# A change to a kernel

A Trainium2 kernel in raw Bass. Each change is traced through the code before it is run; then its result is given, and at the end why.

## The inputs

The reference program's inputs, by name, type and shape:

~~~text
x: float32 [6250, 128]
src: int32 [106250]
dst: int32 [106250]
edge_attr_128: float32 [106250, 128]
edge_attr_16: float32 [106250, 16]
L0_gnn_W1: float32 [256, 512]
L0_gnn_b1: float32 [512]
L0_gnn_W2: float32 [512, 128]
L0_gnn_b2: float32 [128]
L1_gnn_eps: float32 []
L1_gnn_W1: float32 [128, 256]
L1_gnn_b1: float32 [256]
L1_gnn_g1: float32 [256]
L1_gnn_be1: float32 [256]
L1_gnn_W2: float32 [256, 128]
L1_gnn_b2: float32 [128]
L1_gnn_g2: float32 [128]
L1_gnn_be2: float32 [128]
L2_gnn_W1_l: float32 [128, 256]
L2_gnn_W1_r: float32 [128, 256]
L2_gnn_b1: float32 [256]
L2_gnn_W2_l: float32 [256, 128]
L2_gnn_W2_r: float32 [256, 128]
L2_gnn_b2: float32 [128]
L3_gnn_W: float32 [128, 384]
L3_gnn_W_edge: float32 [16, 384]
L3_gnn_att_src: float32 [3, 128]
L3_gnn_att_dst: float32 [3, 128]
L3_gnn_att_edge: float32 [3, 128]
L3_gnn_gat_bias: float32 [384]
L3_gnn_lin_W: float32 [384, 128]
L3_gnn_lin_b: float32 [128]
L3_gnn_ln_g: float32 [128]
L3_gnn_ln_b: float32 [128]
~~~

## The kernel

This version passes the check below. Parts that the changes do not touch are left out, as marked.

~~~python
from contextlib import ExitStack
import concourse.bass as bass
from concourse import mybir
F32 = mybir.dt.float32
I32 = mybir.dt.int32
F16 = mybir.dt.float16
BF16 = mybir.dt.bfloat16
ALU = mybir.AluOpType
ACT = mybir.ActivationFunctionType
AX = mybir.AxisListType
P = 128
CH = 4
HALF = 2
CW = CH // HALF
GE = P * CH
HE = GE // HALF
RING = 4
W = 19
HEADS = 3
NSUM = 1 + 3 * HEADS
# ... lines 21 to 32 left out
def gnn_stack(nc, t, out):
    N = t["x"].shape[0]
    E = t["src"].shape[0]
    H0 = t["L0_gnn_W1"].shape[1] // P
    H1 = t["L1_gnn_W1"].shape[1] // P
    NG = -(-E // (GE * RING)) * RING
    NIT = NG // RING
    EP = NG * GE
    NK = -(-N // W)
    NA = max(N + W, NK * W, -(-N // P) * P)
    TN = 125
    TP = 2
    PN = TN * TP
    NT = N // TN
    NP = N // PN
    EPP = EP // P
    FULL = E // GE
    TAIL = E - FULL * GE - HE
    TAIL_P = TAIL // CW
    NH = NG * HALF
    NE = NG * CH
    NQ = -(-N // P)
    KW = NQ * W
    AH = RING * HALF
    AW = AH * W
    TB = 2
    NS = NIT // TB
    QS = 7
    SL = NQ // QS
# ... lines 62 to 67 left out
    with ctx:
# ... lines 69 to 78 left out
        x1_d = dram("x1_rows", (N, P))
        x2_d = dram("x2_rows", (N, P))
        z_d = dram("z_rows", (N, P))
        q_d = dram("q_rows", (N, P))
        t3_d = dram("x3_rows", (N, ROW3))
        sums_d = dram("node_sums", (NSUM, N))
        adj_d = dram("adjacency", (NIT, P, NQ * AW), F16)
        rcnt_d = dram("rcnt", (N,))
# ... lines 87 to 89 left out
        at_d = dram("attention", (EP, HEADS))
        wl_d = dram("loop_weight", (EP, HEADS))
# ... lines 92 to 98 stand in the diff
        onehot = sb("onehot", [P, RING, CH, W])
        weighted = sb("weighted", [P, RING, CH, HEADS, W])
# ... lines 101 to 112 left out
        key = sb("key", [P, NE + CH])
        row = sb("row", [P, NE + CH])
        meta = sb("meta", [1, NIT, AH], I32)
        missing_i = sb("missing_i", [1, NG + 1], I32)
        base_f = sb("base_f", [1, NH])
        missing_f = sb("missing_f", [1, 1])
        iota_w = sb("iota_w", [P, W])
        iota_x = sb("iota_x", [P, W])
        wrap_x = sb("wrap_x", [P, W])
# ... lines 122 to 129 stand in the diff
            n = 1
# ... lines 131 to 142 stand in the diff
        tmax = sb("tmax", [P, SL])
        pow2 = sb("pow2", [1, 2])
        ident = sb("ident", [P, P])
        ones = sb("ones", [P, P])
        fill_i, mark_i = (wide_f[0:1, (15 + n) * 1024:(15 + n) * 1024 + GE].bitcast(I32) for n in range(2))
        missed = sb("missed", [P, NG])
# ... lines 149 to 151 left out
        rb = sb("rb", [TN, 2, TP, P])
        ub = sb("ub", [TN, 2, TP, P])
# ... lines 154 to 159 stand in the diff
        norm_eps = sb("norm_eps", [P, 1])
        w01 = sb("w01", [P, 2, H0 * P])
# ... lines 162 to 180 left out
        cntB = sb("cntB", [NT, NSUM, TN])
        endB = sb("endB", [NT, TN])
        begB = sb("begB", [NT, TN])
        rcB = sb("rcB", [NT, TN])
# ... lines 185 to 200 left out
        ps = [ctx.enter_context(nc.psum_tensor(f"ps{i}", [P, 512], F32)) for i in range(8)]
# ... lines 202 to 208 left out
        ps_k = [[ps[2 * s + k] for k in range(2)] for s in range(2)]
# ... lines 210 to 216 left out
        w_in = sem("w_in")
# ... lines 218 to 222 left out
        prep_dve = sem("prep_dve")
        rows_loaded = sems("rows_loaded", RING)
        rows_landed = sems("rows_landed", RING)
        idx_ready = sem("idx_ready")
        key_ready = sem("key_ready")
        key_summed = sem("key_summed")
        key_copied = sem("key_copied")
        adj_stored = sems("adj_stored", 2)
        slice_in = sems("slice_in", SL)
# ... lines 232 to 234 left out
        scaled = sem("scaled")
        high_ready = sem("high_ready")
        low_ready = sem("low_ready")
        slice_used = sem("slice_used")
# ... lines 239 to 251 left out
        scores_ready = sem("scores_ready")
# ... lines 253 to 255 left out
        node_sums = sem("node_sums")
# ... lines 257 to 262 left out
        push_zeroed = sem("push_zeroed")
        pushed = sem("pushed")
        sums_out = sem("sums_out")
        sums_in = sem("sums_in")
# ... lines 267 to 274 left out
        node_rc = sem("node_rc")
# ... lines 276 to 289 left out
        class Stage:
# ... lines 291 to 309 left out
            def stored(self, s, n):
                return pair_stored[s], self.stored0[s] + 16 * self.stores * n
        d0 = Stage("d0", "T xT H h Y step done", loads=1, stores=1)
        d1a = Stage("d1a", "T a H h done", loads=1)
        d1b = Stage("d1b", "xT h Y done")
        d1c = Stage("d1c", "xT Y step done", loads=1, stores=1)
# ... lines 316 to 331 stand in the diff
            body(1, 0, 1, True)
            with eng.Fori(1, NP // 2) as u:
                body(2 * u, u, 0, False)
                body(2 * u + 1, u, 1, False)
            body(NP - 1, NP // 2, 0, False)
# ... lines 337 to 346 left out
        KEY_PARTS = ((0, -(-NQ // 2)), (-(-NQ // 2), NQ))
        def slices_in(s, k):
            return 16 * k * (NS + (2 if s == SL - 1 else 1))
# ... lines 350 to 371 left out
        def _(sp):
# ... lines 373 to 436 left out
            sp.wait_ge(scores_ready, 1 + NG)
            missing_groups(x_edges, x_tail)
            def load_rows(s_, a):
                def body(q, u, s, first):
                    if not first:
                        sp.wait_ge(s_.done, q - 1)
                    sp.dma_start(xb[:, s:s + 1, :, :], tiles_of(a, q)).then_inc(pair_landed[s], 16)
                pairs(sp, body)
# ... lines 445 to 466 stand in the diff
                for s in range(SL):
                    full = min((s + 1) * QS * P, N // P * P)
                    to = table[:, s, 0:full - s * QS * P].rearrange("p (q f) -> p q f", f=P)
                    sp.dma_start(to, a[s * QS * P:full, :].rearrange("(q r) f -> r q f", r=P)).then_inc(slice_in[s], 16)
                sp.wait_ge(table_zero, k + 1)
                sp.dma_start(table[0:N % P, SL - 1, (QS - 1) * P:QS * P], a[N // P * P:N, :]).then_inc(slice_in[SL - 1], 16)
                def load_slice(t, s):
                    sp.dma_start(slices[:, s, :, :], batch_pair(t, s)).then_inc(slice_in[s], 16)
                for s in range(SL):
                    sp.wait_ge(low_ready, SL * k + s + 1)
                    load_slice(0, s)
                with sp.Fori(1, NS) as t:
# ... lines 479 to 491 stand in the diff
                    sp.dma_start(group_of(xe_d, g)[:, :, h, :, :], rows[:, i:i + 1, CW * h:CW * (h + 1), 0:P]).then_inc(xe_stored[i], 16)
            for n in range(3):
                sp.wait_ge(d2b.done, NP)
# ... lines 495 to 501 left out
            for i in range(RING):
                sp.wait_ge(xe_stored[i], 16 * HALF * NIT)
                sp.wait_ge(as_stored[i], 16 * NIT)
# ... lines 505 to 522 left out
        def _(pool):
# ... lines 524 to 545 left out
            def stored(s_):
                for s in range(2):
                    pool.wait_ge(*s_.stored(s, (NP + 1 - s) // 2))
# ... lines 549 to 563 left out
            def gather(table, width):
                with pool.Fori(0, NIT):
                    for i in range(RING):
                        pool.wait_ge(idx_ready, pool.snap(idx_next, min_val=1, max_val=1 << 20))
                        pool.reg_add(idx_next, idx_next, 1)
                        for c in range(CH):
                            gather_chunk(i, c, table, width, rows_landed[i])
                pool.reg_add(idx_next, idx_next, RING)
# ... lines 572 to 605 left out
            def split(u, s):
                whole = one_ae[:, :, :, 1:1 + HEADS].rearrange("p i c h -> p (i c) h")
                part = [parts[:, s, :, 1 + HEADS * n:1 + HEADS * (n + 1)] for n in range(3)]
                if isinstance(u, int):
                    pool.wait_ge(scores_ready, 1 + RING * (u + 1))
                else:
                    pool.wait_ge(scores_ready, pool.snap(scored, min_val=1, max_val=1 + NG))
# ... lines 613 to 624 left out
            with pool.Fori(0, NIT // 2 - 1) as k:
                for s in range(2):
                    onehots_b()
# ... lines 628 to 634 stand in the diff
            store_rows(d2a, [(yb, z_d, P), (zb, q_d, P)])
            missing_groups(z_d)
            pool.wait_ge(push_zeroed, 16 * 2 * HEADS)
            for q in range(NP):
                pool.wait_ge(d2b.done, q + 1)
# ... lines 640 to 659 left out
        def _(act):
            def load(dst, src):
                w_loads.up()
                act.dma_start(dst, src).then_inc(w_in, 16)
# ... lines 664 to 670 left out
            def load_ea(g, i):
                act.dma_start(slot_of(ea[:, i, :, :]), group_of(ea16[0:FULL * GE, :], g)).then_inc(ea_landed[i], 16)
            def load_ea_tail(i, n):
                act.dma_start(ea[:, i, 0:CW, :], ea16[FULL * GE:FULL * GE + HE, :].rearrange("(p c) k -> p c k", c=CW)
                              ).then_inc(ea_tail, 16)
                act.wait_ge(ea_tail, 16 * n)
                act.dma_start(ea[0:TAIL_P, i, CW:CH, :], ea16[E - TAIL:E, :].rearrange("(p c) k -> p c k", c=CW)
                              ).then_inc(ea_landed[i], 16)
            for i in range(RING):
                load_ea(i, i)
            with nc.allow_non_contiguous_dma(reason="biases by feature"):
# ... lines 682 to 690 left out
                for at, name, n in ((b11, "L1_gnn_b1", H1), (g11, "L1_gnn_g1", H1), (e11, "L1_gnn_be1", H1),
                                    (b12, "L1_gnn_b2", 1), (g12, "L1_gnn_g2", 1), (e12, "L1_gnn_be2", 1),
                                    (b21, "L2_gnn_b1", H1), (gatb, "L3_gnn_gat_bias", HEADS)):
                    load_col(at, t[name], n)
                load(eps1, t["L1_gnn_eps"].to_broadcast([P, 1]))
                load(w21[:, 0, :], t["L2_gnn_W1_l"])
# ... lines 697 to 723 stand in the diff
            def relu_rows(s_, n_h, bias, use_slot, before=None):
                def body(q, u, s, first):
                    act.wait_ge(s_.T, q + 1)
                    act.activation(xT[:, s, :], ps_t[s], ACT.Copy).then_inc(s_.xT, 1)
# ... lines 728 to 731 left out
                    for m in range(n_h):
                        act.wait_ge(s_.H, n_h * q + m + 1)
                        act.activation(hT[:, s, m, :], ps_h[2 * s + m if use_slot else m], ACT.Relu,
# ... lines 735 to 737 left out
            def deviations0(q, s):
# ... lines 739 to 764 stand in the diff
                    act.activation(blk(wide[:, m, :], q), ps_h[2 * s + m], ACT.Identity,
                                   bias=col[:, b11 + m:b11 + m + 1]).then_inc(d1a.h, 1)
            pairs(act, hidden1)
            def norm1(q, u, s, first):
                if not first:
                    act.wait_ge(d1b.Y, q - 1)
                for m in range(H1):
                    act.activation(hT[:, s, m, :], blk(wide[:, m, :], q), ACT.Relu, bias=bns[:, m, 1:2],
                                   scale=bns[:, m, 0:1]).then_inc(d1b.h, 1)
# ... lines 774 to 779 left out
            def norm2(q, u, s, first):
                if not first:
                    act.wait_ge(d1c.Y, q - 1)
                act.activation(xT[:, s, :], blk(wide[:, 0, :], q), ACT.Identity, bias=bns[:, H1, 1:2],
                               scale=bns[:, H1, 0:1]).then_inc(d1c.xT, 1)
# ... lines 785 to 787 left out
            act.activation(bns[:, H1, 1:2], bns[:, H1, 1:2], ACT.Sqrt, bias=norm_eps[:, :]).then_inc(bn_root, 1)
# ... lines 789 to 803 stand in the diff
                act.activation(xT[:, s, :], ps_t[s], ACT.Copy).then_inc(d2b.xT, 1)
            pairs(act, x3T)
            for i in range(RING):
                load_ea(i, i)
# ... lines 808 to 843 left out
        def _(pe):
# ... lines 845 to 852 left out
            for n in range(2):
                pe.wait_ge(prep_dve, n + 1)
# ... lines 855 to 859 left out
            pe.wait_ge(prep_dve, 3)
            pe.matmul(ps_m[:, 0:NH], ones[0:1, 0:P], base_f[:, :], start=True, stop=True).then_inc(prep_pe, 1)
            pe.wait_ge(prep_dve, 4)
            pe.matmul(ps[6][0:1, 0:NG], ones[:, 0:1], missed[:, :], start=True, stop=True).then_inc(prep_pe, 1)
            pe.wait_ge(prep_dve, 5)
            pe.matmul(ps_m[:, 0:HEADS * EF], ones[0:EF, 0:P], we_d[:, :, :].rearrange("k h e -> k (h e)"),
                      start=True, stop=True).then_inc(prep_pe, 1)
            pe.wait_ge(prep_dve, 6)
            pe.wait_ge(dst_ready, 1)
            def sums(a, sums_too=False, weigh=False, adjacency=False):
                width = HEADS * W if weigh else W
                def half(ha, n, h):
                    pe.wait_ge(key_ready, ha + 1)
# ... lines 873 to 879 stand in the diff
                    for i in range(RING):
                        g = RING * u + i
                        if adjacency:
                            for h in range(HALF):
                                half(HALF * g + h, (HALF * i + h) % 4, h)
                        if weigh:
                            pe.wait_ge(weighted_ready, g + 1)
                        else:
                            pe.wait_ge(onehot_ready, ONEHOTS(a) + g + 1)
                        if sums_too:
                            pe.wait_ge(parts_ready, 5 * (u + 1))
                            pe.wait_ge(onehot_b_ready, g + 1)
                        pe.wait_ge(*arrived(a, i, u))
                        pe.wait_ge(psum_free, HALF * (SUMMED(a) + g + 1))
                        for h in range(HALF):
                            for c in range(CW):
                                n = CW * h + c
                                operand = weighted[:, i, n, :, :].rearrange("p h w -> p (h w)") if weigh else onehot[:, i, n, :]
                                mm = pe.matmul(ps_a[i][:, width * h:width * (h + 1)], packed[i][:, n, :], operand,
                                               start=(c == 0), stop=(c == CW - 1))
                            if sums_too:
                                for c in range(CW):
                                    n = CW * h + c
                                    mm = pe.matmul(ps_n[i][:, W * h:W * (h + 1)], parts[:, s, CH * i + n, :], onehot_b[:, i, n, :],
                                                   start=(c == 0), stop=(c == CW - 1))
                        mm.then_inc(group_summed, 1)
                steps = 2 if sums_too else 1
                with pe.Fori(0, NIT // steps) as k:
                    for s in range(steps):
                        iteration(steps * k + s, s)
                pe.wait_ge(psum_free, FREED(a + 1))
                if adjacency:
                    pe.wait_ge(key_copied, 2 + NH)
# ... lines 913 to 940 left out
            def dense(k):
                pe.wait_ge(low_ready, SL * (k + 1))
                def dense_step(t, b, first):
                    if not first:
                        pe.wait_ge(win_added, TB * AH * (NS * k + t - 1))
                    for s in range(SL):
                        pe.wait_ge(slice_in[s], slices_in(s, k) + (32 if s == SL - 1 else 16) + 16 * (t + 1))
                        for q in range(QS):
                            for part in range(2):
                                mm = pe.matmul(ps_d[b], high_low[:, part, QS * s + q, :], slices[:, s, :, AW * q:AW * (q + 1)],
                                               start=(s == 0 and q == 0 and part == 0),
                                               stop=(s == SL - 1 and q == QS - 1 and part == 1))
                        mm.then_inc(slice_used, 1)
                for b in range(2):
                    dense_step(b, b, True)
                with pe.Fori(1, NS // 2) as v:
                    for b in range(2):
                        dense_step(2 * v + b, b, False)
                pe.wait_ge(win_added, TB * AH * NS * (k + 1))
            def transpose_rows(s_, q, u, s):
                pe.wait_ge(*s_.landed(s, u))
# ... lines 962 to 968 stand in the diff
                transpose_rows(d0, q, u, s)
                pe.wait_ge(d0.xT, q + 1)
                for m in range(H0):
                    if not (first and s == 0):
                        pe.wait_ge(d0.h, H0 * (q - 1) + m + 1)
                    pe.matmul(ps_h[m], w01[:, 0, m * P:(m + 1) * P], blk(wide[:, 2, :], q), start=True, stop=False)
                    pe.matmul(ps_h[m], w01[:, 1, m * P:(m + 1) * P], xT[:, s, :], start=False, stop=True).then_inc(d0.H, 1)
                pe.wait_ge(d0.h, H0 * (q + 1))
                if not first:
                    pe.wait_ge(d0.done, q - 1)
# ... lines 979 to 982 left out
                mm.then_inc(d0.Y, 1)
            pairs(pe, layer0)
            pe.wait_ge(d0.done, NP)
# ... lines 986 to 988 left out
            pe.wait_ge(prep_dve, 7)
            for h in range(HEADS):
                mm = pe.matmul(ps[6][:, h * P:(h + 1) * P], w3T[:, h, :], lin[:, h, :], start=True, stop=True)
            mm.then_inc(prep_pe, 1)
            for h in range(HEADS):
                mm = pe.matmul(ps_m[0:1, 256:256 + P], col[:, gatb + h:gatb + h + 1], lin[:, h, :],
# ... lines 995 to 1001 stand in the diff
                pe.wait_ge(d1a.a, q + 1)
                if not first:
                    pe.wait_ge(d1a.h, H1 * (q - 1))
                for m in range(H1):
                    pe.matmul(ps_h[2 * s + m], w11[:, m * P:(m + 1) * P], aT[:, s, 0, :], start=True, stop=True).then_inc(d1a.H, 1)
# ... lines 1007 to 1015 left out
            def layer1c(q, u, s, first):
                pe.wait_ge(d1c.xT, q + 1)
                if not first:
                    pe.wait_ge(d1c.done, q - 1)
                for k in range(TP):
                    mm = pe.transpose(ps_y[s][:, k, :], xT[:, s, TN * k:TN * (k + 1)], ident[:, :])
                mm.then_inc(d1c.Y, 1)
# ... lines 1023 to 1025 left out
            pe.wait_ge(node_dve, 2)
            for n, a in enumerate((begB[:, :], endB[:, :], *(meanB[:, h, :] for h in range(HEADS)))):
# ... lines 1028 to 1034 stand in the diff
                pe.wait_ge(d2a.xT, q + 1)
                pe.wait_ge(d2a.a, q + 1)
# ... lines 1037 to 1042 left out
                if not first:
                    pe.wait_ge(d2a.done, q - 1)
                for k in range(TP):
                    to = ps_z[s][:, k, :, :].rearrange("p k f -> p (k f)")
                    for m in range(H1):
                        pe.matmul(to, hT[:, s, m, TN * k:TN * (k + 1)], w22[:, m, :, :].rearrange("p k f -> p (k f)"),
                                  start=(m == 0), stop=False)
                    mm = pe.matmul(to, ones[0:1, 0:TN], row2[:, 1:3, :].rearrange("p k f -> p (k f)"), start=False, stop=True)
                mm.then_inc(d2a.Y, 1)
# ... lines 1052 to 1058 stand in the diff
                if not first:
                    pe.wait_ge(d2b.done, q - 1)
# ... lines 1061 to 1099 left out
        def _(v):
# ... lines 1101 to 1177 left out
            def scores(k, u):
# ... lines 1179 to 1182 left out
                for i in range(RING):
                    v.wait_ge(ea_landed[i], 16 * (NIT * k + u + 1))
                    v.tensor_tensor(prod[:, i, :, :, :], ea[:, i, :, :].unsqueeze(2).to_broadcast([P, CH, HEADS, EF]),
                                    we_b[:, :, :].unsqueeze(1).to_broadcast([P, CH, HEADS, EF]), ALU.mult).then_inc(prod_ready, 1)
                for i in range(RING):
                    v.wait_ge(prod_ready, n + i + 1)
                    v.tensor_reduce(one_ae[:, i, :, 1:1 + HEADS], prod[:, i, :, :, :], AX.X, ALU.add).then_inc(scores_ready, 1)
            def sources(g, i):
                v.tensor_copy(idx[:, i, :], src_i[:, bass.ds(CH * g, CH)]).then_inc(idx_ready, 1)
            def sums(a, sums_too=False, weigh=False, adjacency=False):
                def make(g, i):
                    v.tensor_tensor(onehot[:, i, :, :],
                                    dst_rel[:, bass.ds(CH * g, CH)].unsqueeze(2).to_broadcast([P, CH, W]),
                                    iota_w[:, :].unsqueeze(1).to_broadcast([P, CH, W]), ALU.is_equal).then_inc(onehot_ready, 1)
                def keys(g, i):
                    for h in range(HALF):
                        n = (HALF * i + h) % 4
                        v.wait_ge(key_summed, HALF * g + h + 1)
# ... lines 1201 to 1207 stand in the diff
                    v.wait_ge(att_landed[i], 16 * (u + 1))
                    v.tensor_tensor(weighted[:, i, :, :, :],
                                    onehot[:, i, :, :].unsqueeze(2).to_broadcast([P, CH, HEADS, W]),
                                    att[:, i, :, :].unsqueeze(3).to_broadcast([P, CH, HEADS, W]),
                                    ALU.mult).then_inc(weighted_ready, 1)
                v.memset(wide[:, :, :] if weigh else wide[:, 2, :], 0.0).then_inc(dve_step, step.up())
                if sums_too:
                    v.memset(nsum, 0.0).then_inc(dve_step, step.up())
                    scores(0, 0)
# ... lines 1217 to 1225 stand in the diff
                v.wait_ge(dve_step, step.n)
                def iteration(u, last):
                    v.reg_load(regs[0:AH], meta_f[0:1, bass.ds(AH * u, AH)])
                    bases = [v.snap(r, min_val=0, max_val=N - 1) for r in regs[0:AH]]
                    for i in range(RING):
# ... lines 1231 to 1237 left out
                        for h in range(HALF):
                            at = bass.ds(bases[HALF * i + h], W)
                            v.wait_ge(psum_free, FREED(a) + HALF * g + h)
                            if sums_too:
                                v.tensor_tensor(nsum[:, at], nsum[:, at], ps_n[i][:, W * h:W * (h + 1)], ALU.add)
                            if weigh:
                                acc = wide[:, :, at]
                                part = ps_a[i][:, HEADS * W * h:HEADS * W * (h + 1)].rearrange("p (h w) -> p h w", w=W)
                            else:
                                acc = wide[:, 2, at]
                                part = ps_a[i][:, W * h:W * (h + 1)]
# ... lines 1249 to 1256 stand in the diff
                v.wait_ge(psum_free, FREED(a + 1))
            def missing_groups(loaded=0, sums_too=False, weigh=False):
                v.reg_load(miss, missing_i[0:1, NG:NG + 1])
                with v.If(v.snap(miss, min_val=0, max_val=EP) > 0):
                    with v.Fori(0, NG) as g:
                        v.reg_load(miss, missing_i[0:1, bass.ds(g, 1)])
                        with v.If(v.snap(miss, min_val=0, max_val=GE) > 0):
# ... lines 1264 to 1276 left out
                            with v.Fori(0, NK) as k:
# ... lines 1278 to 1302 left out
                                acc = wide[:, :, bass.ds(W * k, W)] if weigh else wide[:, 2, bass.ds(W * k, W)]
                                frm = ps_x.rearrange("p (h w) -> p h w", w=W) if weigh else ps_x[:, 0:W]
                                v.tensor_tensor(acc, acc, frm, ALU.add).then_inc(x_added, 1)
                                v.wait_ge(x_added, n)
# ... lines 1307 to 1317 stand in the diff
                v.tensor_reduce(scale[:, 0:1], tmax[:, :], AX.X, ALU.max).then_inc(dve_step, step.up())
                v.wait_ge(dve_step, step.n)
                v.tensor_copy(tmax[:, 0:1], scale[:, 0:1]).then_inc(table_max, 1)
# ... lines 1321 to 1329 left out
                v.wait_ge(dve_step, step.n)
                v.reciprocal(pow2[:, 0:1], pow2[:, 1:2]).then_inc(table_max, 1)
# ... lines 1332 to 1338 stand in the diff
                                           table[:, s, 0:QS * P], scale[:, 0:1],
                                           high_low[:, 0, QS * s:QS * (s + 1), :].rearrange("p q f -> p (q f)"),
                                           ALU.mult, ALU.subtract).then_inc(low_ready, 1)
                v.memset(wide[:, 2, :], 0.0).then_inc(dve_step, step.up())
                v.wait_ge(dve_step, step.n)
                def add_step(t, b, first):
                    v.reg_load(regs, meta_f[0:1, bass.ds(TB * AH * t, TB * AH)])
                    bases = [v.snap(r, min_val=0, max_val=N - 1) for r in regs]
                    v.wait_ge(slice_used, SL * (NS * k + t + 1))
                    for n in range(TB * AH):
                        before = TB * AH * (NS * k + t) + n
                        if not (first and b == 0 and n == 0 and k == 0):
                            v.wait_ge(win_added, before)
                        acc = wide[:, 2, bass.ds(bases[n], W)]
                        v.scalar_tensor_tensor(acc, ps_d[b][:, W * n:W * (n + 1)], scale[:, 1:2], acc, ALU.mult, ALU.add
                                               ).then_inc(win_added, 1)
                for b in range(2):
                    add_step(b, b, True)
                with v.Fori(1, NS // 2) as t:
                    for b in range(2):
                        add_step(2 * t + b, b, False)
                v.wait_ge(win_added, TB * AH * NS * (k + 1))
            def layer_norm(s_, s, n, r, o, last):
# ... lines 1362 to 1369 left out
                v.wait_ge(s_.step, n + 5)
                for k in range(TP):
# ... lines 1372 to 1378 stand in the diff
                n = 6 * q
                v.wait_ge(d0.Y, q + 1)
                v.tensor_tensor(rb[:, s, :, :], ps_y[s], xb[:, s, :, :], ALU.add).then_inc(d0.step, 1)
                v.wait_ge(d0.step, n + 1)
                if not first:
                    v.wait_ge(*d0.stored(s, u))
# ... lines 1385 to 1391 stand in the diff
                v.tensor_tensor(part[n], w3[:, :, :].rearrange("p h c -> p (h c)"),
                                att_b[:, n, :, :].rearrange("p h c -> p (h c)"), ALU.mult).then_inc(dve_step, step.up())
# ... lines 1394 to 1399 left out
            v.tensor_copy(w3T[:, :, :], ps[6][:, 0:hw].rearrange("p (h c) -> p h c", c=P)).then_inc(prep_dve, 1)
            v.wait_ge(prep_pe, 7)
            v.tensor_copy(fused3[:, :, :], ps[6][:, 0:hw].rearrange("p (h c) -> p h c", c=P)).then_inc(prep_dve, 1)
# ... lines 1403 to 1409 stand in the diff
                for m in range(H1):
                    op = v.bn_stats(bn1[:, m, bass.ds(q, 1), :], blk(wide[:, m, :], q))
                op.then_inc(d1a.done, 1)
            def layer1(q, u, s, first):
                v.wait_ge(d1a.T, q + 1)
                if not first:
                    v.wait_ge(d1a.H, H1 * (q - 1))
                v.scalar_tensor_tensor(aT[:, s, 0, :], ps_t[s], eps1, blk(wide[:, 2, :], q), ALU.mult, ALU.add
                                       ).then_inc(d1a.a, 1)
# ... lines 1419 to 1422 left out
            v.wait_ge(d1a.done, NP)
            def norm(lo, hi, frm, g, e):
                for m in range(lo, hi):
                    v.bn_aggr(bnm[:, m, :], frm[m - lo]).then_inc(dve_step, step.up())
                v.wait_ge(dve_step, step.n)
                v.tensor_copy(bns[:, lo:hi, 1], bnm[:, lo:hi, 1]).then_inc(bn_var, 1)
# ... lines 1429 to 1467 left out
            v.reciprocal(rcB[:, :], rcB[:, :]).then_inc(node_rc, 1)
            v.wait_ge(node_rc, 1)
            v.tensor_tensor(meanB[:, :, :], cntB[:, 1:1 + HEADS, :], rcB[:, :].unsqueeze(1).to_broadcast([NT, HEADS, TN]),
                            ALU.mult).then_inc(dve_step, step.up())
            v.tensor_scalar(begB[:, :], cnt, 0.0, float(4 * EP), ALU.is_equal, ALU.mult).then_inc(dve_step, step.up())
# ... lines 1473 to 1481 left out
            v.tensor_copy(beg_i[:, :], ps_m[0:TN, 64:64 + NT])
            v.tensor_copy(end_i[:, :], ps_m[0:TN, 64 + NT:64 + 2 * NT])
# ... lines 1484 to 1493 stand in the diff
                v.tensor_tensor(aT[:, s, 0, :], blk(wide[:, 2, :], q), blk(rcnt, q), ALU.mult).then_inc(s_.a, 1)
            def rest2(q, u, s, first):
                v.wait_ge(d2a.Y, q + 1)
                if not first:
                    v.wait_ge(*d2a.stored(s, u))
                v.tensor_copy(yb[:, s, :, 0:P], ps_z[s][:, :, 0, :])
                v.tensor_tensor(zb[:, s, :, :], ps_z[s][:, :, 1, :], xb[:, s, :, :], ALU.add).then_inc(d2a.done, 1)
            def layer2(q, u, s, first):
                if not first:
                    v.wait_ge(d2a.H, H1 * (q - 1))
# ... lines 1504 to 1512 stand in the diff
                v.wait_ge(d2b.H, q + 1)
                pj = push[:, bass.ds(TP * q, TP), :]
                v.tensor_copy(yb[:, s, :, P:P + HEADS], ps_v[s][:, :, 0:HEADS])
                v.tensor_copy(pj[:, :, 0:HEADS], ps_v[s][:, :, HEADS:2 * HEADS])
                v.tensor_tensor(psum6[:, s, :, :], ps_v[s][:, :, 0:HEADS], amean[:, bass.ds(TP * q, TP), :], ALU.add
# ... lines 1518 to 1521 left out
                v.scalar_tensor_tensor(pj[:, :, HEADS:2 * HEADS], psum6[:, s, :, :], SLOPE, psum6[:, s, :, :],
                                       ALU.mult, ALU.max).then_inc(d2b.done, 1)
            def layer2b(q, u, s, first):
# ... lines 1525 to 1532 left out
                if not first:
                    v.wait_ge(*d2b.stored(s, u))
                layer_norm(d2b, s, n + 1, rb, yb, d2b.h)
                scores2(q, u, s)
# ... lines 1537 to 1543 stand in the diff
                                ).then_inc(asum_ready, 1)
                if not (first and i == 0):
                    v.wait_ge(xe_stored[(i - 1) % RING], 16 * HALF * (u + (1 if i > 0 else 0)))
                    sources(g - 1 + RING, (i - 1) % RING)
# ... lines 1548 to 1702 left out
~~~

## The check

Each version is built for the chip and then run in the instruction-level simulator with its race detector on. The run must end, and the outputs must be finite and agree with the reference within bounds. A version can fail by a data race, a semaphore race, a deadlock, NaN or inf, wrong values, a read of memory that it has not written, or a refusal by the build. The simulator fills memory that was never written with NaN and refuses most reads of bytes that still belong to an earlier tile.

## Change 1, to the kernel above

~~~diff
--- before.py
+++ after.py
@@ -92,7 +92,7 @@
         wide = sb("wide", [P, 3, NA])
         wide_f = wide[:, :, :].rearrange("p a n -> p (a n)")
         rcnt = wide[:, 1, 0:N]
-        nsum = wide[0:NSUM, 0, :]
+        nsum = wide[0:NSUM, 1, :]
         rows = sb("rows", [P, RING, CH, ROW3])
         packed = [rows[:, i, :, :].rearrange("p c f -> p (c f)")[:, 0:CH * P].rearrange("p (c f) -> p c f", f=P)
                   for i in range(RING)]
@@ -122,8 +122,6 @@
         onehot_x = sb("onehot_x", [P, CH, W])
         weighted_x = sb("weighted_x", [P, CH, HEADS, W])
         iota_k = sb("iota_k", [P, KW], F16)
-        part_a = [wide_f[:, s * (NQ * AW // 2):(s + 1) * (NQ * AW // 2)].bitcast(F16).rearrange("p (q w) -> p q w", w=AW)
-                  for s in range(2)]
         slices = sb("slices", [P, SL, TB, QS * AW], F16)
         slices_f = slices[:, :, :, :].rearrange("p s t w -> p (s t w)").bitcast(F32)
         def early(at, *shape):
@@ -131,12 +129,15 @@
             for size in shape[1:]:
                 n *= size
             return slices_f[0:shape[0], at:at + n]
-        zeros = early(0, P, EPP)
+        zeros = early(SL * TB * QS * AW // 2 - EPP, P, EPP)
         att_b = early(EPP, P, 2, HEADS, P).rearrange("p (n h c) -> p n h c", n=2, c=P)
         w3, lin, w3T, we, ae_b = (early(EPP + (2 + n) * HEADS * P, EF if n > 2 else P, HEADS, P).rearrange("p (h c) -> p h c", c=P)
                                   for n in range(5))
-        key_1h = early(0, P, 2, CW, KW).bitcast(F16).rearrange("p (n c k) -> p n c k", c=CW, k=KW)
-        row_1h = early(2 * CW * KW, P, 2, CW, P).bitcast(F16).rearrange("p (n c k) -> p n c k", c=CW, k=P)
+        row_1h = early(0, P, 2, CW, P).bitcast(F16).rearrange("p (n c k) -> p n c k", c=CW, k=P)
+        key_1h = 2 * CW * P
+        part_a = [a.bitcast(F16).rearrange("p (q w) -> p q w", w=AW)
+                  for a in (wide_f[:, 0:NQ * AW // 2], early(key_1h + CW * KW, P, NQ * AW // 2))]
+        key_1h = early(key_1h, P, CW, KW)
         table = slices[:, :, :, :].rearrange("p s t w -> p s (t w)").bitcast(F32)
         high_low = wide[:, 0, 0:NQ * P].bitcast(F16).rearrange("p (k q f) -> p k q f", k=2, f=P)
         scale = sb("scale", [P, 2])
@@ -154,6 +155,9 @@
         xT = sb("xT", [P, 2, PN])
         aT = sb("aT", [P, 2, 3, PN])
         hT = sb("hT", [P, 2, H0, PN])
+        hT_f = hT[:, :, :, :].rearrange("p s m n -> p (s m n)")
+        key_1h = [a[:, n * CW * KW // 2:(n + 1) * CW * KW // 2].bitcast(F16).rearrange("p (c k) -> p c k", k=KW)
+                  for a in (key_1h, hT_f) for n in range(2)]
         st = sb("st", [TN, 2, TP, 6])
         mv = sb("mv", [TN, 2, TP, 2])
         rstd = sb("rstd", [TN, 2, TP])
@@ -316,16 +320,13 @@
         d2a = Stage("d2a", "T xT a H h Y done", loads=1, stores=2)
         d2b = Stage("d2b", "T xT a H h Y step done", loads=1, stores=1)
         d3 = Stage("d3", "T xT a Y step done", loads=1, stores=1)
-        L0, G1, C3 = range(3)
+        L0, C3 = range(2)
         LEAD = 3
         SUMMED = lambda a: a * NG
         ONEHOTS = lambda a: a * (NG + LEAD)
         FREED = lambda a: HALF * (RING + a * NG)
-        LANDED = lambda k: 16 * NIT * CH * k
-        IDX = lambda k: k * (RING + NG)
+        SCALED = (1, 1, 2)
         def arrived(a, i, u):
-            if a == G1:
-                return rows_landed[i], LANDED(0) + 16 * CH * (u + 1)
             return rows_loaded[i], 16 * ((NIT if a == C3 else 0) + u + 1)
         def pairs(eng, body):
             body(0, 0, 0, True)
@@ -445,22 +446,6 @@
             def stored(s_):
                 for s in range(2):
                     sp.wait_ge(*s_.stored(s, (NP + 1 - s) // 2))
-            sp.wait_ge(node_sums, 1)
-            sp.dma_start(sums_d, nsum[:, 0:N]).then_inc(sums_out, 16)
-            sp.wait_ge(sums_out, 16)
-            sp.dma_start(cntB[:, :, :], sums_d.rearrange("k (j p) -> j k p", p=TN)).then_inc(sums_in, 16)
-            load_rows(d0, t["x"])
-            sp.wait_ge(d0.done, NP)
-            stored(d0)
-            load_rows(d1a, x1_d)
-            sp.wait_ge(d1a.done, NP)
-            load_rows(d1c, x1_d)
-            sp.wait_ge(node_rc, 1)
-            sp.dma_start(rcnt_d.rearrange("(j p) -> j p", p=TN), rcB[:, :]).then_inc(sums_out, 16)
-            sp.wait_ge(sums_out, 32)
-            sp.wait_ge(d1c.done, NP)
-            sp.dma_start(rcnt, rcnt_d.unsqueeze(0).to_broadcast([P, N])).then_inc(sums_in, 16)
-            stored(d1c)
             def load_dense(k, a):
                 if k > 0:
                     sp.wait_ge(slice_used, SL * NS * k)
@@ -479,13 +464,32 @@
                     for s in range(SL):
                         sp.wait_ge(slice_used, SL * (NS * k + t - 1) + s + 1)
                         load_slice(t, s)
+            sp.wait_ge(node_sums, 1)
+            sp.dma_start(sums_d, nsum[:, 0:N]).then_inc(sums_out, 16)
+            sp.wait_ge(sums_out, 16)
+            sp.dma_start(cntB[:, :, :], sums_d.rearrange("k (j p) -> j k p", p=TN)).then_inc(sums_in, 16)
+            load_rows(d0, t["x"])
+            sp.wait_ge(d0.done, NP)
+            stored(d0)
             for n in range(2):
                 sp.wait_ge(adj_stored[n], 16 * NIT // 2)
-            load_dense(0, x2_d)
+            sp.wait_ge(prep_dve, 9)
+            sp.wait_ge(push_zeroed, 16 * 2 * HEADS)
+            load_dense(0, x1_d)
+            load_rows(d1a, x1_d)
+            sp.wait_ge(d1a.done, NP)
+            load_rows(d1c, x1_d)
+            sp.wait_ge(node_rc, 1)
+            sp.dma_start(rcnt_d.rearrange("(j p) -> j p", p=TN), rcB[:, :]).then_inc(sums_out, 16)
+            sp.wait_ge(sums_out, 32)
+            sp.wait_ge(d1c.done, NP)
+            sp.dma_start(rcnt, rcnt_d.unsqueeze(0).to_broadcast([P, N])).then_inc(sums_in, 16)
+            stored(d1c)
+            load_dense(1, x2_d)
             load_rows(d2a, x2_d)
             sp.wait_ge(d2a.done, NP)
             stored(d2a)
-            load_dense(1, z_d)
+            load_dense(2, z_d)
             load_rows(d2b, q_d)
             def store_xe(g, i):
                 for h in range(HALF):
@@ -628,7 +632,6 @@
                     split(2 * k + 2 + s, s)
             onehots_b(NIT - 1)
             store_rows(d0, [(yb, x1_d, P)])
-            gather(x1_d, P)
             missing_groups(x1_d)
             store_rows(d1c, [(yb, x2_d, P)])
             missing_groups(x2_d)
@@ -697,27 +700,47 @@
                 load(w21[:, 1, :], t["L2_gnn_W1_r"])
                 load(w22[:, :, 0, :], t["L2_gnn_W2_l"].rearrange("(k p) m -> p k m", p=P))
                 load(w22[:, :, 1, :], t["L2_gnn_W2_r"].rearrange("(k p) m -> p k m", p=P))
-                load(w3[:, :, :].rearrange("p h c -> p (h c)"), t["L3_gnn_W"])
-                load(lin[:, :, :], t["L3_gnn_lin_W"].rearrange("(h p) m -> p h m", p=P))
-                for n, name in enumerate(("L3_gnn_att_src", "L3_gnn_att_dst")):
-                    load(att_b[:, n, :, :].rearrange("p h c -> p (h c)"),
-                         t[name].rearrange("h c -> (h c)").unsqueeze(0).to_broadcast([P, HEADS * P]))
                 for n, name in enumerate(("L3_gnn_ln_g", "L3_gnn_ln_b")):
                     load(ln_gb[:, n, :], t[name].unsqueeze(0).to_broadcast([TN, P]))
             for k in range(2 * HEADS):
                 act.dma_start(push_d.rearrange("(p j) h -> p (j h)", p=P)[:, k * EPP:(k + 1) * EPP], zeros
                               ).then_inc(push_zeroed, 16)
-            with act.Fori(0, NIT - 2) as u:
+            def next_edges(u):
                 for i in range(RING):
                     act.wait_ge(scores_ready, 1 + RING * u + i + 1)
-                    load_ea(RING * (u + 1) + i, i)
-            for i in range(RING):
-                g = NG - RING + i
-                act.wait_ge(scores_ready, 1 + g - RING + 1)
-                if g < FULL:
-                    load_ea(g, i)
-                else:
-                    load_ea_tail(i, 1)
+                    if isinstance(u, int) and RING * (u + 1) + i == FULL:
+                        load_ea_tail(i, 1)
+                    else:
+                        load_ea(RING * (u + 1) + i, i)
+            def copy_batch(u, v, s, first):
+                if not first:
+                    act.wait_ge(adj_stored[s], 16 * v)
+                for n in range(AH):
+                    act.wait_ge(key_summed, 4 + AH * u + n + 1)
+                    for k, (lo, hi) in enumerate(KEY_PARTS):
+                        op = act.activation(part_a[s][:, lo:hi, W * n:W * (n + 1)],
+                                            ps_k[n % 2][k][:, 0:(hi - lo) * W].rearrange("p (q w) -> p q w", w=W), ACT.Copy)
+                    op.then_inc(key_copied, 1)
+                act.wait_ge(key_copied, 2 + AH * (u + 1))
+                act.dma_start(adj_d[bass.ds(u, 1), :, :].rearrange("b r w -> r b w"),
+                              part_a[s].rearrange("p q w -> p (q w)").unsqueeze(1)).then_inc(adj_stored[s], 16)
+            for n in range(2):
+                next_edges(n)
+                copy_batch(n, 0, n, True)
+            with act.Fori(1, NIT // 2 - 1) as v:
+                for n in range(2):
+                    next_edges(2 * v + n)
+                    copy_batch(2 * v + n, v, n, False)
+            next_edges(NIT - 2)
+            for n in range(2):
+                copy_batch(NIT - 2 + n, NIT // 2 - 1, n, False)
+            for n in range(2):
+                act.wait_ge(adj_stored[n], 16 * NIT // 2)
+            load(w3[:, :, :].rearrange("p h c -> p (h c)"), t["L3_gnn_W"])
+            load(lin[:, :, :], t["L3_gnn_lin_W"].rearrange("(h p) m -> p h m", p=P))
+            for n, name in enumerate(("L3_gnn_att_src", "L3_gnn_att_dst")):
+                load(att_b[:, n, :, :].rearrange("p h c -> p (h c)"),
+                     t[name].rearrange("h c -> (h c)").unsqueeze(0).to_broadcast([P, HEADS * P]))
             def deviations(s_, s, steps):
                 act.wait_ge(s_.step, steps)
                 act.activation(rstd[:, s, :], mv[:, s, :, 1], ACT.Sqrt, bias=norm_eps[0:TN, :]).then_inc(root, 1)
@@ -739,26 +762,14 @@
                 deviations(d0, s, 6 * q + 5)
             pairs(act, relu_rows(d0, H0, b01, False, deviations0))
             deviations0(NP - 1, 0)
-            def copy_batch(u, v, s, first):
-                if not first:
-                    act.wait_ge(adj_stored[s], 16 * v)
-                for n in range(AH):
-                    act.wait_ge(key_summed, 4 + AH * u + n + 1)
-                    for k, (lo, hi) in enumerate(KEY_PARTS):
-                        op = act.activation(part_a[s][:, lo:hi, W * n:W * (n + 1)],
-                                            ps_k[n % 2][k][:, 0:(hi - lo) * W].rearrange("p (q w) -> p q w", w=W), ACT.Copy)
-                    op.then_inc(key_copied, 1)
-                act.wait_ge(key_copied, 2 + AH * (u + 1))
-                act.dma_start(adj_d[bass.ds(u, 1), :, :].rearrange("b r w -> r b w"),
-                              part_a[s].rearrange("p q w -> p (q w)").unsqueeze(1)).then_inc(adj_stored[s], 16)
+            def high_parts(k):
+                act.wait_ge(scaled, SCALED[k])
+                for s in range(SL):
+                    act.wait_ge(slice_in[s], slices_in(s, k) + (32 if s == SL - 1 else 16))
+                    act.activation(high_low[:, 0, QS * s:QS * (s + 1), :].rearrange("p q f -> p (q f)"), table[:, s, 0:QS * P],
+                                   ACT.Copy, scale=scale[:, 0:1]).then_inc(high_ready, 1)
             act.wait_ge(sums_out, 16)
-            for n in range(2):
-                copy_batch(n, 0, n, True)
-            with act.Fori(1, NIT // 2) as v:
-                for n in range(2):
-                    copy_batch(2 * v + n, v, n, False)
-            for n in range(2):
-                act.wait_ge(adj_stored[n], 16 * NIT // 2)
+            high_parts(0)
             def hidden1(q, u, s, first):
                 for m in range(H1):
                     act.wait_ge(d1a.H, H1 * q + m + 1)
@@ -789,15 +800,9 @@
             act.wait_ge(bn_ready, 2)
             pairs(act, norm2)
             deviations1(NP - 1, 0)
-            def high_parts(k):
-                act.wait_ge(scaled, k + 1)
-                for s in range(SL):
-                    act.wait_ge(slice_in[s], slices_in(s, k) + (32 if s == SL - 1 else 16))
-                    act.activation(high_low[:, 0, QS * s:QS * (s + 1), :].rearrange("p q f -> p (q f)"), table[:, s, 0:QS * P],
-                                   ACT.Copy, scale=scale[:, 0:1]).then_inc(high_ready, 1)
-            high_parts(0)
+            high_parts(1)
             pairs(act, relu_rows(d2a, H1, b21, True))
-            high_parts(1)
+            high_parts(2)
             def x3T(q, u, s, first):
                 deviations(d2b, s, 8 * q + 5)
                 act.wait_ge(d2b.T, q + 1)
@@ -873,7 +878,7 @@
                     pe.wait_ge(key_copied, ha + 1)
                     for k, (lo, hi) in enumerate(KEY_PARTS):
                         for c in range(CW):
-                            mm = pe.matmul(ps_k[h][k][:, 0:(hi - lo) * W], row_1h[:, n, c, :], key_1h[:, n, c, lo * W:hi * W],
+                            mm = pe.matmul(ps_k[h][k][:, 0:(hi - lo) * W], row_1h[:, n, c, :], key_1h[n][:, c, lo * W:hi * W],
                                            start=(c == 0), stop=(c == CW - 1))
                     mm.then_inc(key_summed, 1)
                 def iteration(u, s):
@@ -962,7 +967,7 @@
                 for k in range(TP):
                     mm = pe.transpose(ps_t[s][:, TN * k:TN * (k + 1)], xb[:, s, k, :], ident[0:TN, 0:TN])
                 mm.then_inc(s_.T, 1)
-            sums(L0, sums_too=True)
+            sums(L0, sums_too=True, adjacency=True)
             missing_groups(loaded=True, sums_too=True)
             pe.wait_ge(w_in, 16 * w_loads.n)
             def layer0(q, u, s, first):
@@ -995,7 +1000,7 @@
                                start=(h == 0), stop=(h == HEADS - 1))
             mm.then_inc(prep_pe, 1)
             pe.wait_ge(prep_dve, 9)
-            sums(G1, adjacency=True)
+            dense(0)
             missing_groups()
             def layer1(q, u, s, first):
                 transpose_rows(d1a, q, u, s)
@@ -1028,7 +1033,7 @@
                 mm = pe.transpose(ps_m[0:TN, 64 + n * NT:64 + (n + 1) * NT], a, ident[0:NT, 0:NT])
             mm.then_inc(node_pe, 1)
             pe.wait_ge(node_dve, 3)
-            dense(0)
+            dense(1)
             missing_groups()
             def layer2(q, u, s, first):
                 transpose_rows(d2a, q, u, s)
@@ -1052,7 +1057,7 @@
             pairs(pe, layer2)
             pe.wait_ge(d2a.done, NP)
             scale_products()
-            dense(1)
+            dense(2)
             missing_groups()
             def layer2b(q, u, s, first):
                 pe.wait_ge(d2b.a, q + 1)
@@ -1201,7 +1206,7 @@
                         for c in range(CW):
                             at = CH * g + CW * h + c
                             v.tensor_scalar(row_1h[:, n, c, :], iota_k[:, 0:P], row[:, bass.ds(at, 1)], None, ALU.is_equal)
-                            op = v.tensor_scalar(key_1h[:, n, c, :], iota_k[:, :], key[:, bass.ds(at, 1)], None, ALU.is_equal)
+                            op = v.tensor_scalar(key_1h[n][:, c, :], iota_k[:, :], key[:, bass.ds(at, 1)], None, ALU.is_equal)
                         op.then_inc(key_ready, 1)
                 def weights(g, u, i):
                     v.wait_ge(onehot_ready, ONEHOTS(a) + g + 1)
@@ -1217,9 +1222,6 @@
                 for g in range(LEAD):
                     make(g, g)
                 if adjacency:
-                    for g in range(RING):
-                        sources(g, g)
-                    v.wait_ge(push_zeroed, 16 * 2 * HEADS)
                     keys(0, 0)
                 if weigh:
                     weights(0, 0, 0)
@@ -1249,8 +1251,6 @@
                             v.tensor_tensor(acc, acc, part, ALU.add).then_inc(psum_free, 1)
                         if sums_too and i == 0 and not last:
                             scores(0, u + 1)
-                        if adjacency:
-                            sources(g + RING, i)
                 with v.Fori(0, NIT - 1) as u:
                     iteration(u, False)
                 iteration(NIT - 1, True)
@@ -1307,11 +1307,12 @@
                             if loaded:
                                 v.memset(x_mark[:, :], 0.0).then_inc(x_done, 1)
             def table_parts(k):
-                v.wait_ge(slice_used, SL * NS * k) if k else None
+                if k:
+                    v.wait_ge(slice_used, SL * NS * k)
                 v.memset(table[:, SL - 1, (QS - 1) * P:QS * P], 0.0).then_inc(table_zero, 1)
             def scale_parts():
                 for s in range(SL):
-                    v.wait_ge(slice_in[s], slices_in(s, 1) + (32 if s == SL - 1 else 16))
+                    v.wait_ge(slice_in[s], slices_in(s, 2) + (32 if s == SL - 1 else 16))
                     v.tensor_reduce(tmax[:, s:s + 1], table[:, s, 0:QS * P], AX.X, ALU.max, apply_absolute_value=True
                                     ).then_inc(dve_step, step.up())
                 v.wait_ge(dve_step, step.n)
@@ -1332,7 +1333,7 @@
                 v.wait_ge(scale_pe, 2)
                 v.tensor_copy(scale[:, :], ps_m[:, P:P + 2]).then_inc(scaled, 1)
             def dense(k):
-                v.wait_ge(scaled, k + 1)
+                v.wait_ge(scaled, SCALED[k])
                 for s in range(SL):
                     v.wait_ge(high_ready, SL * k + s + 1)
                     v.scalar_tensor_tensor(high_low[:, 1, QS * s:QS * (s + 1), :].rearrange("p q f -> p (q f)"),
@@ -1372,7 +1373,7 @@
                     op = v.tensor_scalar(o[:, s, k, 0:P], r[:, s, k, :], mv[:, s, k, 0:1], rstd[:, s, k:k + 1],
                                          ALU.subtract, ALU.mult)
                 op.then_inc(last, 1)
-            sums(L0, sums_too=True)
+            sums(L0, sums_too=True, adjacency=True)
             missing_groups(loaded=4, sums_too=True)
             v.memset(x_mark[:, :], 0.0).then_inc(node_sums, 1)
             def layer0(q, u, s, first):
@@ -1385,7 +1386,6 @@
                 layer_norm(d0, s, n + 1, rb, yb, d0.done)
             pairs(v, layer0)
             v.wait_ge(w_in, 16 * w_loads.n)
-            hT_f = hT[:, 0, :, :].rearrange("p m n -> p (m n)")
             hw = HEADS * P
             part = [hT_f[:, 0:hw], hT_f[:, hw:2 * hw]]
             for n in range(2):
@@ -1403,7 +1403,11 @@
             v.wait_ge(prep_pe, 8)
             v.tensor_tensor(row2[:, 3, :], row2[:, 3, :], ps_m[0:1, 256:256 + P], ALU.add).then_inc(prep_dve, 1)
             v.wait_ge(prep_dve, 9)
-            sums(G1, adjacency=True)
+            v.wait_ge(push_zeroed, 16 * 2 * HEADS)
+            table_parts(0)
+            v.memset(scale[:, 0:1], 2.0 ** 10)
+            v.memset(scale[:, 1:2], 2.0 ** -10).then_inc(scaled, 1)
+            dense(0)
             missing_groups()
             def stats1(q):
                 v.wait_ge(d1a.h, H1 * (q + 1))
@@ -1484,10 +1488,8 @@
             v.tensor_copy(amean[:, :, :], ps_m[0:TN, 64 + 2 * NT:64 + (2 + HEADS) * NT].rearrange("p (h j) -> p j h", h=HEADS)
                           ).then_inc(node_dve, 1)
             v.wait_ge(node_dve, 3)
-            table_parts(0)
-            v.memset(scale[:, 0:1], 2.0 ** 10)
-            v.memset(scale[:, 1:2], 2.0 ** -10).then_inc(scaled, 1)
-            dense(0)
+            table_parts(1)
+            dense(1)
             missing_groups()
             v.wait_ge(sums_in, 32)
             def mean(s_, q, s):
@@ -1504,9 +1506,9 @@
                 mean(d2a, q, s)
                 rest2(q, u, s, first)
             pairs(v, layer2)
-            table_parts(1)
+            table_parts(2)
             scale_parts()
-            dense(1)
+            dense(2)
             missing_groups()
             def scores2(q, u, s):
                 n = 8 * q + 6
@@ -1537,7 +1539,7 @@
             pairs(v, layer2b)
             def edge_scores(g, u, i, first):
                 v.wait_ge(scores_ready, 1 + NG + g + 1)
-                v.wait_ge(rows_landed[i], LANDED(1) + 16 * CH * (u + 1))
+                v.wait_ge(rows_landed[i], 16 * CH * (u + 1))
                 if not first:
                     v.wait_ge(as_stored[i], 16 * u)
                 v.tensor_tensor(asum[:, i, :, :], rows[:, i, :, P:P + HEADS], one_ae[:, i, :, 1:1 + HEADS], ALU.add
~~~

### Trace

1. Hunks in order.
 - `nsum` moves from plane 0 to plane 1 of `wide`. `part_a`, `zeros`, `row_1h` and `key_1h` are re-placed; `key_1h` becomes a list of four views, two in `slices` and two in `hT`.
 - `G1`, `LANDED` and `IDX` go; `SCALED` comes.
 - sp: `load_dense` runs three times, first on `x1_d`. Pool: `gather(x1_d, P)` goes.
 - act: edge loads are interleaved with `copy_batch`; the `w3`, `lin` and `att_b` loads come after it; there are three `high_parts`.
 - pe and v: adjacency joins L0, G1 becomes `dense(0)`, and later denses are renumbered. `sources` leaves `sums`, and `edge_scores` waits on a smaller count.

2. Sizes. `AH`=8, `AW`=152. `ps_k` must hold (hi-lo)*19 words in 512, so NQ ≤ 52. NQ is a multiple of 7, and `pairs` needs NP odd. N=6250 with NQ=49 fits (NP=25, SL=7, KW=931); it is taken as the example. `slices_f` then holds 7*2*7*152/2 = 7448 words, and NA=6272.

3. New map of `slices_f`: `row_1h` is 0..512. `key_1h` starts at 2*CW*P=512, length CW*KW=1862, to 2374. `part_a[1]` is 2374..6098 (49*76=3724). `zeros` begins at 7448-EPP. Does it meet `part_a[1]`? `ps_m[:, 0:NH]` is one bank, so NH ≤ 512, NG ≤ 256 and EPP=4*NG ≤ 1024. The start is at least 6424, so they are disjoint. The dropped `push_zeroed` wait before `keys(0, 0)` is therefore not needed there.

4. The four keys: each view is CW*KW//2=931 words, or 1862 f16 values, which is (c k) with k=931. `hT_f` needs 1862 words; `part` already took 768 words from one half of `hT` (H0*250), so H0 ≥ 4 and 2000 words exist. `key_1h` is an int when `part_a` uses it, then a tile, then the list; each use matches its stage. Can `hT` be overwritten early? ACT writes it only after `d0.H`, which PE posts after its adjacency matmuls, and the Trainium skill's tensor engine page states that matmuls complete in program order. Closed.

5. `wide`: `part_a[0]` takes words 0..3724 of plane 0, below 6272. `nsum` is in plane 1 and the sums in plane 2. ACT writes plane 1 first in `hidden1`, after `act.wait_ge(sums_out, 16)`. `rcnt` comes later, after `d1c.done`. No overlap in time.

6. `att_b`, `w3` and `lin` lie at EPP and above, over the keys and `part_a[1]`. Their loads follow `act.wait_ge(adj_stored[n], 16 * NIT // 2)`, and the last copy has waited for `key_summed` 4+NH, so PE has read every key. PE and v wait for all of `w_in` before use; PE does so after L0, so no cycle arises. `we` and `ae_b` belong to preparation, and `prep_dve` 6 precedes the L0 matmuls.

7. Could the ACT interleaving deadlock? Order: `next_edges(0)`, `copy_batch(0)`, `next_edges(1)`, and so on.
 - v runs `scores(0, 0)` before its loop, so `next_edges(0)` passes. In iteration 0 after group 0, v runs `scores(0, 1)`, which needs `ea_landed` 32, already issued.
 - In iteration 1, `scores(0, 2)` needs `next_edges(1)`, which stands behind `copy_batch(0)`, which needs `key_summed` 5..12. v has seen group 4 summed, so PE has made those halves.
 - PE half 10 needs `key_copied` 11, the first copy of batch 1, behind `next_edges(1)`, which needs only the scores of iteration 1. Those are done after group 0.
 - The middle repeats this. At the end `next_edges(NIT-2)` loads the last groups, then two copies run with no edge load. `RING*(u+1)+i == FULL` takes the tail in an int call; the old code loaded the tail in the same place.
 The chain closes.

8. Store counts: slot s gets one store at first, one per v in 1..NIT/2-2, and one last: NIT/2, or 16*NIT/2 in total. The last call waits 16*(NIT/2-1) before rewriting its half. Correct.

9. PSUM: `ps_k` is banks 0 to 3. L0 also writes `ps_a[i]` and `ps_n[i]`. The old G1 held `ps_a` together with `ps_k`, so `ps_a` is clear of it. Is `ps_n` clear? Its definition lies in omitted lines 202 to 208. `psum_free` and `group_summed` guard `ps_a[i]` and `ps_n[i]` as one unit, so sharing a bank between those two would be safe; the printed lines show no collision with `ps_k`. Open on unseen lines. Before layer 0, `pe.wait_ge(key_copied, 2 + NH)` holds PE until ACT has read `ps_k`.

10. `dense(0)`: sp waits for `d0.done`, stored rows, `adj_stored`, `prep_dve` 9 and `push_zeroed` before writing the table. `prep_dve` 9 follows `prep_pe` 8, so `lin`, `w3T` and `att_b` have been read. v waits for `push_zeroed` before its table memset, which covers words 7152..7280 inside `zeros`. `table_zero` 1, 2, 3 match k+1. `slices_in(s, k)` and `slice_used` are linear in k, and `scale_parts` now uses index 2.

11. `high_parts(1)`: `SCALED[1]`=1 is met long before. Is plane 0 free? The table load of k=1 follows `d1c.done` NP and `slice_used` SL*NS, and ACT waits for `slice_in` from it, so both `norm2` and PE's `dense(0)` reads are past. For k=2, `scaled` reaches 2 through `scale_parts`. In `dense(0)`, `hidden1` overwrites plane 0 only after `d1a.H`, issued behind `dense(0)` on PE.

12. Values: x1 is `(r - mean) * rstd` over 128 features, so |x1| ≤ about 11.3, and times 2^10 about 11,600, inside f16. The high and low parts keep the precision used for x2, and the adjacency counts are the same ones.

13. Removed gather: `rows_landed` now rises only in the last gather, so 16*CH*(u+1) is right. C3 is 1, and `SUMMED`, `ONEHOTS` and `FREED` count two passes. `IDX` has no printed use; the gather runs on register `idx_next`.

14. Weighing: every printed reuse is ordered. The riskiest new access is the `w3` and `att_b` load over `part_a[1]` and the keys, closed by the `adj_stored` waits; the residual doubt is the bank of `ps_n`. The forecast is that the version passes.

Verdict before the run: it passes the check (chance of passing: 76 in 100).

### Result

The version failed with a data race.

~~~text
RaceCondition: Single-core race (core 0)
WRITE(slices) without proper synchronization with prior op WRITE(slices) which is DVE instruction #3177, but this WRITE is only synchronized with DVE instructions through #3166. The current op is SDMA packets on HWDGE queue of Activation (qActDynamicHW) engines 0,1,2,3,4,5,6,7,8,9,10,11,12,13,14,15 (#292 on engine 0).
Prior Instruction I-6152 : DVE TensorScalarPtr out=[dt.float16@slices_set+2886:[[14896, 128], [1, 931]]] in=[dt.float16@iota_k_set:[[931, 128], [1, 931]], dt.float32@key_set+834:[[836, 128], [1, 1]]] op0=AluOpType.is_equal reverse0=False op1=AluOpType.bypass reverse1=False apply_transpose=False is_tensor_scalar_addr=False is_scalar_tensor_tensor=False is_tensor_tensor_scan=False negate_second_output=False 
Current Instruction I-2201 : ACT DMACopy wait:S[adj_stored1]>=416 out=[dt.float32@slices_set+1600:[[7448, 128], [1, 384]]] in=[dt.float32@in_L3_gnn_W_set:[[384, 128], [1, 384]]] queue=qActDynamicHW mode=Copy oob_is_err=True cce_op=AluOpType.bypass single_packet=False ant_dge_precooked=True  update:S[w_in]+=16
~~~

## Trying a fix

The current write is the ACT load of `w3`, words 1600 to 1984 of `slices`. The prior one, DVE #3177, writes 931 f16 values from element 2886, word 1443: `key_1h[1]`, c=0. Its scalar is column 834 of `key`, whose rows hold 836. NE is 832, so 834 is CH*NG + CW: group NG, one past the end. `keys` runs ahead into that spare group, and PE never sums it. Neither `key_summed` nor `adj_stored` therefore covers these writes; step 6 counted only summed keys. Moving `w3`, `lin` and `att_b` behind `copy_batch` set the fault off. ACT needs the spare group's own `key_ready`: HALF*(NG+1) increments in all. One wait before the first load covers `lin` and `att_b` too; the table loads already follow `prep_dve` 9.

~~~diff
--- before.py
+++ after.py
@@ -737,4 +737,5 @@
             for n in range(2):
                 act.wait_ge(adj_stored[n], 16 * NIT // 2)
+            act.wait_ge(key_ready, HALF * (NG + 1))
             load(w3[:, :, :].rearrange("p h c -> p (h c)"), t["L3_gnn_W"])
             load(lin[:, :, :], t["L3_gnn_lin_W"].rearrange("(h p) m -> p h m", p=P))
~~~

`key_ready` starts from zero, since PE's first half waits for 1, and the spare halves bring it to NH+2. Their own waits on `key_summed` ask for NH+1 and NH+2, below the 4+NH that PE reaches, so ACT cannot wait forever. After the wait all three loads follow every key write. The remaining risk is a fault after the first pass, in `dense(0)` or the last gather, which the failed run never reached; the printed orderings there hold. Chance of passing: 83 in 100.

The patched version passed the check.

The run confirms that the spare group's key writes and the loads of `w3`, `lin` and `att_b` are now ordered; the patched version was not run on a chip. `att_b` takes two loads, so four loads, not three, stand behind the wait. The patch cures the fault: ACT waits for the last keys, whose bytes `att_b`, `w3` and `lin` all overlap. No other place shows the same slip in the printed lines. That `keys` runs ahead rests on the message, since the call stands in left-out lines.

## Why change 1 failed

Two writes to the same bytes of `slices` need an order, and a wait on the consumer gives none for a write that the producer makes after the last increment the consumer waits for. In the passing kernel the loads came before the keys, and `load_dense(0, x2_d)` followed `d1a.done`, which DVE posts after `sums(G1, adjacency=True)`. On a chip the failing code orders nothing here either, since the engines synchronise by semaphores.

The trace in hindsight. Step 6 went wrong: "the last copy has waited for `key_summed` 4+NH, so PE has read every key". It assumed that every key written is a key read. Step 14 named this same load as the riskiest access and closed it with the same waits. Both steps also laid these loads over `part_a[1]`, which is false at this size: with `EPP`=832, `lin` ends at word 2368, below the start of `part_a[1]` at 2374.

The printed hint was `key = sb("key", [P, NE + CH])`: the loop reads column `CH * g + CW * h + c`, so the padding of `CH` columns is there for g=`NG`. Counting `key_ready` would then have given 418 increments, against PE's highest wait of 416.

The layout sums of steps 3 and 4 recount correctly: 2374 to 6098, and 931 words a view. Step 9 left the bank of `ps_n` open; the patched version passes with it unchanged.

To carry over. When a buffer filled by a producer that runs ahead of its consumer is reused by another engine's load, compare the producer's total increments with the consumer's last wait. A wait on the consumer covers the producer's writes only up to the last increment that the consumer has waited for, directly or through another engine.
